# A change to a kernel

A Trainium2 kernel in raw Bass. Each change is traced through the code before it is run; then its result is given, and at the end why.

## The inputs

From the reference program:

~~~python
kernel_name = 'mk_gnn_ffn_d1_gnn_r8_68f33d'
~~~

The reference program's inputs, by name, type and shape:

~~~text
x: float32 [6250, 256]
src: int32 [106250]
dst: int32 [106250]
edge_weight: float32 [106250]
L0_gnn_W: float32 [256, 256]
L0_gnn_a1: float32 [256, 1]
L0_gnn_a2: float32 [256, 1]
L0_ffn_W_fx: float32 [256, 512]
L0_ffn_b_fx: float32 [512]
L0_ffn_W_x: float32 [256, 512]
L0_ffn_b_x: float32 [512]
L0_ffn_W_slice: float32 [64, 64]
L0_ffn_b_slice: float32 [64]
L0_ffn_W_q: float32 [64, 64]
L0_ffn_W_k: float32 [64, 64]
L0_ffn_W_v: float32 [64, 64]
L0_ffn_W_out: float32 [512, 256]
L0_ffn_b_out: float32 [256]
L0_ffn_temperature: float32 [1, 8, 1, 1]
~~~

## The kernel

This version passes the check below. Parts that the changes do not touch are left out, as marked.

~~~python
import numpy as np
from contextlib import ExitStack
import concourse.bass as bass
from concourse import mybir
F32 = mybir.dt.float32
BF16 = mybir.dt.bfloat16
I32 = mybir.dt.int32
U8 = mybir.dt.uint8
ALU = mybir.AluOpType
ACT = mybir.ActivationFunctionType
AX = mybir.AxisListType
P = 128
N = 6250
F = 256
E = 106250
NB = -(-N // P)
TAIL = N - (NB - 1) * P
ECOL = E // P
# ... lines 19 to 26 stand in the diff
T = NT1 + NB * TQ
OV = -(-(E // P + NB) // 2) * 2
PB = TL * P + P
LL = NB * PB + OV * P + (EC - ECOL) * P
SL = 18
RING = SL - 1
CH = 4
GC = 32
HC = GC // 2
RUN = 80
# ... lines 37 to 47 stand in the diff
D = 64
HG = H * G
NP2 = H // 2
GW = F + 1
U = 8
Q = 7
assert NB % Q == 0
EPS = 1e-5
SCALE = float(D) ** -0.5
ds = bass.ds
class Chain:
    def __init__(self, eng, sem):
        self.eng, self.sem, self.n, self.loop, self.per = eng, sem, 0, 0, 0
# ... lines 61 to 70 left out
def build(nc, x, src, dst, ew, W, a1, a2, W_fx, b_fx, W_x, b_x, W_slice, b_slice, W_q, W_k, W_v,
          W_out, b_out, temp, out, gtab, srt, ovs):
    with ExitStack() as ctx:
        def sb(name, shape, dt=F32):
            return ctx.enter_context(nc.sbuf_tensor(name, shape, dt))
        def sem(name):
            return ctx.enter_context(nc.semaphore(name))
        bank = [ctx.enter_context(nc.psum_tensor(f"bank{i}", [P, 512], F32)) for i in range(8)]
        res = sb("res", [P, NB, F])
# ... lines 80 to 82 left out
        srec = sb("srec", [P, 2, T])
        RW = max(SL * GW, 4736)
        SW = max((SL + 1) * P, 2308)
        rows_t = sb("rows", [P, RW])
        rows = rows_t[:, 0:SL * GW].rearrange("p (u w) -> p u w", w=GW)
        S_t = sb("S", [P, SW])
        S = S_t[:, 0:(SL + 1) * P].rearrange("p (u r) -> p u r", r=P)
# ... lines 90 to 97 left out
        carve = Carve(big, NB * GW, 4 * NB * P)
# ... lines 99 to 111 left out
        nti = carve(NB, I32)
        first = carve(NB)
# ... lines 114 to 121 stand in the diff
        lower = carve(P)
        carve = Carve(rows_t, 2056 + 1024, RW)
# ... lines 124 to 129 left out
        carve = Carve(lg[:, :, :].rearrange("p k n -> p (k n)"), 0, 2 * HG)
# ... lines 131 to 136 left out
        carve = Carve(big, 0, NB * GW)
# ... lines 138 to 162 left out
        carve = Carve(rows_t, 0, RW)
# ... lines 164 to 171 left out
        orow = carve(GW)
        oS = carve(P)
        carve = Carve(S_t, 0, SW)
        Wg = carve(2 * GW).rearrange("p (k w) -> p k w", k=2)
        a2b = carve(F)
# ... lines 177 to 183 stand in the diff
        Pm = carve(NP2 * F).rearrange("p (c f) -> p c f", f=F)
# ... lines 185 to 188 left out
        carve = Carve(S_t, 0, SW)
# ... lines 190 to 193 left out
        ident = sb("ident", [P, P])
        ones = sb("ones", [P, P])
# ... lines 196 to 206 left out
        Wxr = srec[:, :, :].rearrange("p t k -> p (t k)")[:, 0:1024].rearrange("p (k m f) -> p k m f", k=2, m=2)
# ... lines 208 to 210 left out
        neededi = sb("neededi", [1, 4, NB], I32)
# ... lines 212 to 218 stand in the diff
        bst = sb("bst", [P, 6])
        bmv = sb("bmv", [P, 2])
        def col(n):
            return bc[:, n:n + 1]
# ... lines 223 to 255 left out
        s_clear = sem("s_clear")
# ... lines 257 to 263 stand in the diff
        s_cnt = sem("s_cnt")
# ... lines 265 to 276 left out
        s_g1 = sem("s_g1")
        s_gr = sem("s_gr")
# ... lines 279 to 283 left out
        s_out = sem("s_out")
        s_run = sem("s_run")
# ... lines 286 to 311 left out
        s_var = sem("s_var")
        s_rs0 = sem("s_rs0")
        s_rs = sem("s_rs")
        s_xn = sem("s_xn")
# ... lines 316 to 318 left out
        s_gx = sem("s_gx")
        s_gt = sem("s_gt")
        s_gd = [sem(f"s_gd{k}") for k in range(4)]
        s_pt = sem("s_pt")
# ... lines 323 to 334 left out
        s_seg = sem("s_seg")
# ... lines 336 to 360 left out
        wloads = []
# ... lines 362 to 375 left out
        LAST = NB - 1
        def turn(n):
            return n % SL
# ... lines 379 to 418 left out
        SEEN = {t: NT1 + i + 1 for i, t in enumerate(built)}
# ... lines 420 to 426 stand in the diff
            i = STEPS.index(c)
            return bound[0:n, i:i + 1]
# ... lines 429 to 435 stand in the diff
            cuts = [lo + (hi - lo) * i // 4 for i in range(5)]
            return [range(cuts[i], cuts[i + 1]) for i in range(4)]
        def run_bank(g):
            return bank[1 + 4 * (g % 2)] if g > G1 else bank[1]
        def quad_at(g):
            return run_bank(g)[:, F:F + P] if g > G1 else run_bank(g)[:, 2 * RUN:2 * RUN + 11 * GC]
        block = ctx.enter_context(nc.Block())
        @block.sync
        def _(sp):
# ... lines 445 to 451 left out
            for k in range(2):
                sp.dma_start(srt[k * LL:k * LL + NB * PB, :].rearrange("(p t) o -> p (t o)", p=P),
# ... lines 454 to 461 stand in the diff
            with sp.Fori(0, NB // 4) as i:
                for k in range(4):
                    store_g(i * 4 + k, k)
# ... lines 465 to 473 stand in the diff
            sp.wait_ge(s_run, 32 * G2)
# ... lines 475 to 477 left out
            sp.wait_ge(s_run, 32 * NG)
# ... lines 479 to 485 left out
            def lists(lo, hi, sem):
# ... lines 487 to 497 left out
            with sp.If_ne(slow, 0):
                sp.wait_ge(s_nov, 1)
                nov = sp.value_load(novi[0:1, 0:1], min_val=1, max_val=OV)
                with sp.Fori(0, nov) as t:
                    sp.wait_ge(s_oadd, t + 1)
                    for k in range(2):
                        sp.dma_start(orec[:, k:k + 1], srt[ds(t * P + (k * LL + NB * PB), P), :]).then_inc(s_orec, 16)
# ... lines 505 to 507 left out
            sp.sem_inc(s_free, 1)
# ... lines 509 to 522 left out
            def store_o(b, k, n=P):
                sp.wait_ge(s_os, b + 1)
                sp.dma_start(out[ds(b * P, n), :], ot[0:n, k, :]).then_inc(s_od[k], 16)
# ... lines 526 to 532 left out
        def _(pool):
# ... lines 534 to 541 left out
            pool.memset(ones[:, :], 1.0).then_inc(s_const, 1)
            pool.memset(ones3[:, :], 1.0).then_inc(s_const, 1)
            def send(g, h):
# ... lines 545 to 551 left out
                pool.sem_inc(s_tick, 1)
# ... lines 553 to 555 left out
            def fetch1(lo, hi):
                for n in range(lo, hi):
                    if n in (0, CH * KA, NB * KA):
                        pool.wait_ge(s_idx, 1 + (n > 0) + (n > CH * KA))
                        pool.sem_inc(s_tick, 1)
                    if n % WG == 0 and n >= SL:
                        pool.wait_ge(s_seg, before(min(n + WG, NT1) - 1))
                        pool.sem_inc(s_tick, 1)
                    pool.indirect_dma_start(
                        rows[:, turn(n), :], None, gtab[:, :],
                        bass.IndirectOffsetOnAxis(ap=ring1[:, n:n + 1], axis=0)).then_inc(s_row[turn(n)], 16)
            for g in range(G1):
                for h in range(2):
                    send(g, h)
            for k in range(4):
# ... lines 571 to 581 stand in the diff
            send(NG - 1, 1)
            fetch1(EARLY + 8, NT1)
            pool.wait_ge(s_slow, 1)
            slow = pool.to_reg(pool.value_load(slowi[0:1, 0:1], min_val=0, max_val=1))
            def scatter(i, k, start=False):
                for n, t in enumerate((packf, ewf)):
                    if n == 1 or not start:
                        pool.wait_ge(s_scat[k], i * 32 * U + n * 16 * U)
                    if n == 1:
                        pool.sem_inc(s_tick, 1)
# ... lines 592 to 594 left out
                    pool.tensor_copy(ring_r[:, k, :], t[:, ds((i * 2 + k) * U, U)]).then_inc(s_stage, 1)
                    pool.wait_ge(s_stage, (i * 2 + k) * 2 + n + 1)
                    pool.sem_inc(s_tick, 1)
# ... lines 598 to 609 left out
            with pool.If_ne(slow, 0):
# ... lines 611 to 615 left out
                with pool.Fori(0, nov) as t:
                    pool.wait_ge(s_oidx, t + 1)
                    pool.sem_inc(s_tick, 1)
# ... lines 619 to 623 left out
            def flag(i, b):
                return pool.to_reg(pool.value_load(neededi[0:1, i, b:b + 1], min_val=0, max_val=1))
            def gather(b):
# ... lines 627 to 633 left out
                for u in range(TS):
                    if freed(b, u) > seen[0]:
                        seen[0] = freed(b, u)
                        pool.wait_ge(s_seg, seen[0])
                        pool.sem_inc(s_tick, 1)
# ... lines 639 to 642 left out
                with pool.If_ne(more, 0):
                    pool.wait_ge(s_seg, freed(b, TS))
                    pool.sem_inc(s_tick, 1)
                    tile(TS, s_more)
                with pool.If_ne(most, 0):
                    pool.wait_ge(s_seg, freed(b, TS + 1))
                    pool.sem_inc(s_tick, 1)
# ... lines 650 to 653 left out
        def _(dve):
# ... lines 655 to 660 left out
            v.memset(res[:, LAST, :], 0.0).then_inc(s_clear, 1)
# ... lines 662 to 692 left out
            def flag(g):
                k = g % 2
                if g >= 2:
                    dve.wait_ge(s_base, g - 1)
                step(v.tensor_tensor(flags4[k][:, :, :, 1:HS],
                                     hib[:, g * GC:(g + 1) * GC].rearrange("p (h j) -> p h j", h=2).unsqueeze(1)
                                     .broadcast_to([P, NB, 2, HC]),
                                     buckets, ALU.is_equal))
                v.tensor_tensor(folded[k], flags4[k][:, :, :, 1:HC // 2 + 1], flags4[k][:, :, :, HC // 2 + 1:HS],
                                ALU.add).then_inc(s_flag, 1)
            def values(g, h):
                k = g % 2
                if g:
                    dve.wait_ge(s_put, g * 2 + h - 1)
                for i, t in enumerate((packf, ewf)):
                    w = vals2[:, i, h * HC:(h + 1) * HC] if g > G1 + 1 else t[:, g * GC + h * HC:g * GC + (h + 1) * HC]
                    m = v.tensor_tensor(hot_v[h][:, :, i, :],
                                        flags4[k][:, :, h, 1:HS].rearrange("p b j -> p j b"),
                                        w.unsqueeze(2).broadcast_to([P, HC, NB]), ALU.mult)
                m.then_inc(s_hv, 1)
            def ranks(g):
                k = g % 2
                dve.wait_ge(s_bs, g + 1)
                if g <= G1 + 1:
                    step(v.tensor_tensor_scan(run, reset, flags[k], 0.0, ALU.mult, ALU.add))
                else:
                    for lo in range(0, 2 * NB, 25):
                        n = min(25, 2 * NB - lo) * HS
                        m = v.tensor_tensor_scan(run[:, lo * HS:lo * HS + n], reset2[:, 0:n], flags[k][:, lo * HS:lo * HS + n],
                                                 0.0, ALU.mult, ALU.add)
                    step(m)
            def counts(g):
                k = g % 2
                if g >= 2:
                    dve.wait_ge(s_tot, g)
                for h in range(2):
                    m = v.tensor_tensor(cntp[k][:, h, :, :],
                                        run4[:, :, h, HC:HS].rearrange("p b o -> p o b").broadcast_to([P, 2, NB]),
                                        flags4[k][:, :, h, 0:1].rearrange("p b o -> p o b").broadcast_to([P, 2, NB]),
                                        ALU.subtract)
                m.then_inc(s_cp, 1)
                v.tensor_tensor(halved(prod, HC), run4[:, :, :, 1:HS], flags4[k][:, :, :, 1:HS], ALU.mult).then_inc(s_prod, 1)
            def quad(g):
                at = rank2 if g > G1 + 1 else rankf[:, g * GC:(g + 1) * GC]
                dve.wait_ge(s_quad, g + 1)
                step(v.tensor_reduce(at, quad_at(g).rearrange("p (q j) -> p j q", j=GC), AX.X, ALU.add))
                if g > G1 + 1:
                    v.tensor_copy(rankf[:, g * GC:(g + 1) * GC], rank2)
            def hot(g, h):
                if g:
                    dve.wait_ge(s_put, g * 2 + h - 1)
                r = rank2[:, h * HC:(h + 1) * HC] if g > G1 + 1 else rankf[:, g * GC + h * HC:g * GC + (h + 1) * HC]
                v.tensor_tensor(hot_s[h], r.unsqueeze(2).broadcast_to([P, HC, RUN]),
                                iota1[:, 0:RUN].unsqueeze(1).broadcast_to([P, HC, RUN]), ALU.is_equal).then_inc(s_hs, 1)
            def place(g):
                k = g % 2
                dve.wait_ge(s_tot, g + 1)
                if g:
                    dve.wait_ge(s_run, g * 32 - 16)
                v.tensor_scalar(idx[:, k, 1:2], bank[2][0:VB, 1:2], edge(TL), floor_of(g), ALU.min, ALU.max)
                for n, at, least in ((G1, 5, KA), (G2, 6, HEAD)):
                    if g == n - 1:
                        v.tensor_scalar(part[0:VB, at:at + 1], bank[2][0:VB, 0:1], edge(least), None, ALU.is_lt)
                v.tensor_scalar(idx[:, 1 - k, 0:1], bank[2][0:VB, 0:1], edge(TL), floor_of(g + 1),
                                ALU.min, ALU.max).then_inc(s_idx0, 1)
            def gate(p):
# ... lines 759 to 788 stand in the diff
            dve.wait_ge(s_wxs, 1)
            tbc = tb[:, :].unsqueeze(2)
# ... lines 791 to 794 left out
            v.tensor_tensor(bxr.rearrange("p (h g) -> p h g", g=G),
                            bank[3][0:3, :].rearrange("p (h g) -> p h g", g=G),
                            bsr[:, :].unsqueeze(1).broadcast_to([3, H, G]), ALU.add).then_inc(s_wxd, 1)
            def bias():
                step(v.tensor_tensor(bxr.rearrange("p (h g) -> p h g", g=G), bxr.rearrange("p (h g) -> p h g", g=G),
                                     tb[0:3, :].unsqueeze(2).broadcast_to([3, H, G]), ALU.mult))
                step(v.tensor_copy(bxh, bxr))
                step(v.tensor_tensor(bxr, bxr, bxh, ALU.subtract))
                step(v.tensor_copy(bxm, bxr))
                step(v.tensor_tensor(bxr, bxr, bxm, ALU.subtract))
                step(v.tensor_scalar(bxf, bxh, pick[:, 0:1], None, ALU.mult))
                step(v.scalar_tensor_tensor(bxf, bxm, pick[:, 1:2], bxf, ALU.mult, ALU.add))
# ... lines 807 to 840 stand in the diff
                v.tensor_copy(low, n)
                v.tensor_scalar(ring, r, 7, None, ALU.logical_shift_right).then_inc(s_idx, 1)
            def decode1(lo, hi, i):
                dve.wait_ge(s_list[i], 32)
                decode(tmpi[:, lo:hi], lof1[:, lo:hi], ring1[:, lo:hi], srec[:, 0, lo:hi], sloti[:, lo:hi])
                dve.wait_ge(s_idx, i + 1)
            def select1(ns):
                for n in ns:
                    if n >= SL:
# ... lines 850 to 856 stand in the diff
                        dve.wait_ge(s_gd[k], 16 * len(range(k, NB, 4)))
                    decode1(0, CH * KA, 0)
                    step(v.tensor_copy(reset2, reset[:, 0:25 * HS]))
                ranks(g)
                pair(g, 0)
# ... lines 862 to 868 stand in the diff
                    step(v.tensor_copy(vals2, packew.rearrange("p (v n) -> p v n", v=2)[:, :, g * GC:(g + 1) * GC]))
                values(g, 0)
                pair(g, 2)
                select1(tiles[1])
                values(g, 1)
                pair(g, 3)
                quad(g)
                hot(g, 0)
# ... lines 877 to 888 stand in the diff
            select1(range(EARLY - SLAG, EARLY + 6))
# ... lines 890 to 914 left out
            with dve.If_ne(slow, 0):
                gstep = Chain(dve, s_gen)
                dve.wait_ge(s_run, 32 * NG)
                dve.wait_ge(s_seg, NT1)
# ... lines 919 to 929 left out
                dve.sem_inc(s_cnt, 1)
# ... lines 931 to 945 left out
                with dve.Fori(0, NB) as b:
# ... lines 947 to 949 left out
                    dve.sem_inc(s_tick, 1)
# ... lines 951 to 956 left out
            with dve.If_ne(slow, 0):
# ... lines 958 to 975 left out
                with dve.Fori(0, nov) as t:
# ... lines 977 to 987 left out
                    v.tensor_tensor(accf[:, ds(off, GW)], accf[:, ds(off, GW)], bank[0][:, 0:GW], ALU.add).then_inc(s_oadd, 1)
                    dve.wait_ge(s_oadd, t + 2)
            step(v.tensor_copy(part[:, :], iota[:, 0:Q]))
            v.tensor_copy(var[:, 0:Q], part[:, :]).then_inc(s_ovd, 1)
            def decode2(c):
                n = min(CH, NB - c * CH) * TQ
                lo = NT1 + c * CH * TQ
                decode(pki[:, 0:n], lof[:, c % 2, 0:n], ring_i[:, c % 2, 0:n], srec[:, 0, lo:lo + n], loi[:, 0:n])
                dve.wait_ge(s_idx, 4 + c)
            def select(b, lo, hi):
                for u in range(lo, hi):
                    n = (b % CH) * TQ + u
                    if S_freed(b, u):
                        dve.wait_ge(s_seg, S_freed(b, u))
                    v.tensor_scalar(S[:, S_slot(b, u), :], iota[:, :], lof[:, b // CH % 2, n:n + 1],
                                    srec[:, 1, NT1 + b * TQ + u:NT1 + b * TQ + u + 1], ALU.is_equal, ALU.mult).then_inc(s_S, 1)
            def feat(b):
                return res[:, ds(b, 1), :].rearrange("p o f -> p (o f)")
            def take(b):
                k = b % 2
                dve.wait_ge(s_seg, done(b, TQ - 1))
                dve.wait_ge(s_ov[k], 16 * (b // 2 + 1))
                v.tensor_tensor(ag[:, :], bank[k][:, 0:GW], ovr[:, k, :], ALU.add).then_inc(s_ev, 1)
# ... lines 1011 to 1018 left out
            def shift(b):
                if b >= 2:
                    dve.wait_ge(*summed(b - 2))
                v.tensor_tensor(heads(lg[:, b % 2, :]), heads(bank[4][:, :]),
                                hm[:, 0, :].unsqueeze(2).broadcast_to([P, H, G]), ALU.subtract).then_inc(s_ls, 1)
            def weights(b):
# ... lines 1025 to 1028 left out
                v.tensor_tensor(w, w, hm[:, 2, :].unsqueeze(2).broadcast_to([P, H, G]), ALU.mult).then_inc(s_sw, 1)
            def gnn(b):
# ... lines 1031 to 1033 left out
                v.scalar_tensor_tensor(col(ZA), col(ZD), -1.0, col(ZD), ALU.mult, ALU.min).then_inc(s_z1, 1)
# ... lines 1035 to 1038 left out
                v.scalar_tensor_tensor(col(LD), col(ZD), 0.0, col(LG), ALU.max, ALU.add).then_inc(s_l2, 1)
# ... lines 1040 to 1048 left out
                dve.sem_inc(s_tick, 1)
                step(v.bn_stats(bst[:, :], feat(b)))
                dve.sem_inc(s_tick, 1)
                step(v.bn_aggr(bmv[:, :], bst[:, :]))
# ... lines 1053 to 1059 stand in the diff
                v.scalar_tensor_tensor(col(NM), bmv[:, 0:1], -1.0, col(RS), ALU.mult, ALU.mult).then_inc(s_rs, 1)
            dve.wait_ge(s_srec[0], 96)
# ... lines 1062 to 1089 left out
            v.reciprocal(nrm[:, 1, :], nrm[:, 0, :]).then_inc(s_mn, 1)
# ... lines 1091 to 1118 left out
            v.tensor_tensor(al[:, :, :], sc, nrm[:, 0, :].unsqueeze(2).broadcast_to([P, NP2, G]),
                            ALU.subtract).then_inc(s_mic, 1)
# ... lines 1121 to 1146 left out
        def _(act):
# ... lines 1148 to 1150 left out
            def guess(n, d, t, v):
                act.wait_ge(s_var, n)
                step(a.activation(t, v, ACT.Ln))
                a.activation(d, t, ACT.Exp, scale=-0.5).then_inc(s_rs0, 1)
            def front(g):
                k = g % 2
                act.wait_ge(s_base, g + 1)
                if g >= 2:
                    act.wait_ge(s_cp, g - 1)
                a.copy(flags4[k][:, :, :, 0], bank[0][:, 0:2 * NB].rearrange("p (b h) -> p b h", h=2)).then_inc(s_bs, 1)
            def runs_out(g):
                k = g % 2
                act.wait_ge(s_put, g * 2 + 2)
# ... lines 1164 to 1175 stand in the diff
                if p >= 2:
                    act.wait_ge(s_gm, (p - 1) * 2)
                a.copy(xT1[:, p % 2, 0:w], bank[6][:, 0:w]).then_inc(s_pc, 1)
# ... lines 1179 to 1202 stand in the diff
                            act.wait_ge(s_pd[k], 16 * (i // 2))
                        a.copy(ovr[:, k, :], bank[6 + k][:, 0:GW]).then_inc(s_evac, 1)
# ... lines 1205 to 1211 left out
            front(1)
# ... lines 1213 to 1215 left out
            act.wait_ge(s_w, 16 * len(wloads))
            for i in range(3):
# ... lines 1218 to 1230 stand in the diff
                    pair(g, i)
            for g in range(G1 + 1, NG):
                runs_out(g - 1)
                for i, ns in enumerate(share(g, LAG)):
                    evac(ns)
                    if i == 0 and g + 1 < NG:
# ... lines 1237 to 1239 left out
            def main(b):
                act.wait_ge(s_z1, b + 1)
                a.activation(col(EX), col(ZA), ACT.Exp).then_inc(s_l1, 1)
                act.wait_ge(s_l1, b * 2 + 1)
                a.activation(col(LG), col(EX), ACT.Ln, bias=1.0).then_inc(s_l1, 1)
                if b:
                    act.wait_ge(s_x1, b)
                a.activation(pos[:, :], ag[:, 0:F], ACT.Relu, scale=col(RI)).then_inc(s_rel, 1)
                act.wait_ge(s_l2, b + 1)
                a.activation(neg[:, :], neg[:, :], ACT.Exp, scale=col(LD)).then_inc(s_ex, 1)
                if b:
                    crossed(b - 1)
                if b >= 2:
# ... lines 1253 to 1260 stand in the diff
                             bias=col(NM), scale=col(RS)).then_inc(s_xn, 1)
# ... lines 1262 to 1268 left out
            def expo(b):
                act.wait_ge(s_ls, b + 1)
                a.activation(lg[:, b % 2, :], lg[:, b % 2, :], ACT.Exp).then_inc(s_le, 1)
# ... lines 1272 to 1292 left out
            act.sem_inc(s_nacc, 1)
            act.wait_ge(*summed(LAST))
            act.wait_ge(s_mn, 1)
            for c in range(2, NP2):
                m = a.activation(Mn[:, c, :], bank[3][:, (c % 2) * F:(c % 2 + 1) * F], ACT.Identity, bias=zcol[:, 0:1],
                                 scale=nrm[:, 1, c:c + 1])
# ... lines 1299 to 1307 left out
            a.activation(al[:, :, :], al[:, :, :], ACT.Exp, scale=SCALE).then_inc(s_mia, 1)
            act.wait_ge(s_mid, 7)
            a.copy(Pm[:, 2:4, :], bank[7][:, :].rearrange("p (c f) -> p c f", f=F)).then_inc(s_ma, 1)
            def load(b, k, first):
                if not first:
                    act.wait_ge(s_o, b - 1)
                a.copy(stg[:, k, :].rearrange("p (c n) -> p c n", n=P), swt[:, :, ds(b * P, P)]).then_inc(s_wl, 1)
# ... lines 1315 to 1321 left out
        def _(pe):
            def mm(o, l, r, start=True, stop=True):
                return nc.tensor.matmul(o, l, r, start=start, stop=stop, skip_group_check=True)
            def above(g):
                k = g % 2
                pe.wait_ge(s_flag, g + 1)
                if g:
                    pe.wait_ge(s_bs, g)
                for j in range(HC // 2):
                    m = mm(bank[0][:, 0:VB], lowerb, folded[k][:, :, :, j], j == 0, j == HC // 2 - 1)
                m.then_inc(s_base, 1)
            def quads(g):
                pe.wait_ge(s_prod, g + 1)
                if g:
                    pe.wait_ge(s_out, g if g <= G1 else g - 1)
                o = quad_at(g)
                wide = o.shape[-1]
                for n in range(0, NB * GC, wide):
                    w = min(wide, NB * GC - n)
                    m = mm(o[:, 0:w], identb, prod[:, n:n + w], n == 0, n + wide >= NB * GC)
                m.then_inc(s_quad, 1)
            def put(g, h, lo=0, hi=HC):
                if lo == 0:
                    pe.wait_ge(s_hv, g * 2 + h + 1)
                    pe.wait_ge(s_hs, g * 2 + h + 1)
                for j in range(lo, hi):
                    m = mm(run_bank(g)[0:VB, h * RUN:(h + 1) * RUN], hot_v[h][:, j, :, :].rearrange("p v b -> p (v b)"),
                           hot_s[h][:, j, :], j == 0, j == HC - 1)
                if hi == HC:
                    m.then_inc(s_put, 1)
# ... lines 1352 to 1354 left out
            def total(g):
                k = g % 2
                fresh = g == 0
                pe.wait_ge(s_cp, g + 1)
                if g:
                    pe.wait_ge(s_idx0, g + 1)
                if not fresh:
                    add(1, 2, 1 - k, 1)
                if fresh:
                    for i in range(2):
                        mm(bank[2][0:VB, 0:2], identb[0:VB, 0:VB], startb[0:VB, i, :], i == 0, False)
# ... lines 1366 to 1378 stand in the diff
                for k, b in enumerate(blocks(p)):
                    if b >= 4:
                        pe.wait_ge(s_gt, b - 3)
# ... lines 1382 to 1396 stand in the diff
                        b = i - NB
                        pe.wait_ge(s_back[b % 3], 16 * (b // 3 + 1))
# ... lines 1399 to 1409 stand in the diff
                t.then_inc(s_wxt, 1)
            pe.wait_ge(s_wxc, 3)
            for c in range(NP2):
                for k in range(2):
# ... lines 1414 to 1430 stand in the diff
                above(g + 1)
                pair(g, 1)
                pair(g, 2)
                pair(g, 3)
# ... lines 1435 to 1441 stand in the diff
                quads(g)
                total(g)
                if g + 1 < NG:
                    above(g + 1)
                segment1(tiles[1])
                put(g, 0)
# ... lines 1448 to 1454 left out
            nc.tensor.transpose(bank[0][0:1, 2 * P:3 * P], part[:, 0:1], ident[:, :]).then_inc(s_longt, 1)
# ... lines 1456 to 1458 left out
            with pe.If_ne(slow, 0):
                pe.wait_ge(s_cnt, 1)
                mm(bank[0][:, 0:NB], lower, cnt[:, :])
                mm(bank[0][:, 64:64 + NB], ones[:, :], cnt[:, :]).then_inc(s_pre, 1)
                pe.wait_ge(s_nov, 1)
                nov = pe.value_load(novi[0:1, 0:1], min_val=1, max_val=OV)
                mm(bank[0][0:NB, 128:129], ctf[0:1, :], ones[0:1, 0:1]).then_inc(s_ctc, 1)
# ... lines 1466 to 1471 left out
                with pe.Fori(0, nov) as t:
# ... lines 1473 to 1475 left out
                    mm(bank[0][:, 0:GW], oS, orow).then_inc(s_oseg, 1)
            pe.wait_ge(s_zs, 1)
            pe.wait_ge(s_need, 1)
            pe.wait_ge(s_out, NG)
# ... lines 1480 to 1484 left out
            def segment(b, lo, hi):
                for u in range(lo, hi):
# ... lines 1487 to 1495 left out
                    m = mm(bank[b % 2][:, 0:GW], S[:, S_slot(b, u), :], rows[:, slot(b, u), :], u == 0, u == TQ - 1)
                    if u in MARKS:
                        m.then_inc(s_seg, 1)
            def spin(n, at):
# ... lines 1500 to 1506 stand in the diff
                    t.then_inc(s_rt, 1)
            def logits(b):
                if b:
                    pe.wait_ge(s_ls, b)
                mm(bank[4][:, :], ones3[:, :], P3[:, :], True, False)
# ... lines 1512 to 1650 left out
~~~

## The check

Each version is built for the chip and then run in the instruction-level simulator with its race detector on. The run must end, and the outputs must be finite and agree with the reference within bounds. A version can fail by a data race, a semaphore race, a deadlock, NaN or inf, wrong values, a read of memory that it has not written, or a refusal by the build. The simulator fills memory that was never written with NaN and refuses most reads of bytes that still belong to an earlier tile.

## Change 1, to the kernel above

~~~diff
--- before.py
+++ after.py
@@ -19,8 +19,9 @@
 EREST = E - ECOL * P
 EC = -(-(ECOL + 1) // 32) * 32
 TL = 19
-KA = 3
-HEAD = 2 * KA
+KS = (2, 4)
+KA = KS[0]
+HEAD = sum(KS)
 NT1 = NB * HEAD
 TS = TL - 2 - HEAD
 TQ = TS + 2
@@ -37,11 +38,13 @@
 NG = EC // GC
 HS = HC + 1
 VB = 2 * NB
-G1 = 6
+G1 = 5
 G2 = 12
-PER = 6
+PER = 5
+FIRST = 7
+CUT = 14
 NPAIR = -(-NB // 2)
-assert (G1 - 1) * PER >= NPAIR + 3
+assert FIRST + G1 * PER >= NPAIR + 3
 WG = 3
 H = 8
 G = 64
@@ -114,8 +117,7 @@
         limit = carve(NB)
         jump = carve(NB)
         st6 = carve(6 * NB).rearrange("p (b s) -> p b s", s=6)
-        mean = carve(NB)
-        var, lnv, rstd, nmr, nwt = carve(NB), carve(NB), carve(NB), carve(NB), carve(NB)
+        var, lnv, rstd, std, nrs, nwt = carve(NB), carve(NB), carve(NB), carve(NB), carve(NB), carve(NB)
         carve = Carve(rows_t, 0, RW)
         mask = carve(EC // 4, U8)
         onesb = carve(EC // 2, BF16)
@@ -177,7 +179,7 @@
         xT1 = carve(4 * F).rearrange("p (q f) -> p q f", q=2)
         carve = Carve(rows_t, 0, 2056)
         Gt = carve(4 * GW).rearrange("p (k w) -> p k w", k=4)
-        xn1 = carve(4 * F).rearrange("p (k f) -> p k f", k=4)
+        scr = carve(F)
         carve = Carve(rows_t, 0, RW)
         Wfx = carve(2 * HG).rearrange("p (k n) -> p k n", k=2)
         Wo = carve(NP2 * F).rearrange("p (c f) -> p c f", f=F)
@@ -212,7 +214,7 @@
         idx = sb("idx", [VB, 2, 2], I32)
         ctcol = sb("ctcol", [NB, 1])
         part = sb("part", [P, Q])
-        sm = sb("sm", [P, 2, 4])
+        sm = sb("sm", [P, 2, 8])
         hm = sb("hm", [P, 3, H])
         RI, ZD, ZA, EX, LG, LD, VA, LV, RS, NW, NM = range(11)
         bc = sb("bc", [P, 11])
@@ -257,7 +259,12 @@
         s_zero = sem("s_zero")
         s_edge = sem("s_edge")
         s_zdma = sem("s_zdma")
-        s_x = sem("s_x")
+        s_x = [sem(f"s_xl{k}") for k in range(2)]
+        s_v1 = sem("s_v1")
+        s_q1 = sem("s_q1")
+        s_r1 = sem("s_r1")
+        s_wm = sem("s_wm")
+        s_wmd = sem("s_wmd")
         s_w = sem("s_w")
         s_dve = sem("s_dve")
         s_act = sem("s_act")
@@ -420,7 +427,14 @@
         def blocks(p):
             return [b for b in (2 * p, 2 * p + 1) if b < NB]
         def turn_of(g, i):
-            return (g - 2) * PER + i
+            return FIRST + (g - 1) * PER + i
+        def tile_of(n):
+            if n < NB * KS[0]:
+                i, u = divmod(n, KS[0])
+                return i, u, u == KS[0] - 1
+            i, u = divmod(n - NB * KS[0], KS[1])
+            return NB + i, u, u == KS[1] - 1
+        parts = ((0, 2 * FIRST), (2 * FIRST, NB))
         support_bank = (3, 4, 5, 7)
         STEPS = (0, KA, HEAD, TL - 2, TL - 1, TL)
         def edge(c, n=VB):
@@ -429,7 +443,11 @@
         def floor_of(g):
             return edge(0 if g < G1 else KA if g < G2 else HEAD)
         EARLY = NT1 - 14
-        early = {g: tuple(max(0, EARLY * (g - G1 - 1 + i)) // (NG - G1 - 1) for i in range(2)) for g in range(G1, NG)}
+        def begun(g):
+            if g <= CUT:
+                return max(0, NB * KA * (g - G1 - 1)) // (CUT - G1 - 1)
+            return NB * KA + (EARLY - NB * KA) * (g - CUT) // (NG - CUT)
+        early = {g: (begun(g), begun(g + 1)) for g in range(G1, NG)}
         LAG, SLAG = 9, 5
         def share(g, late):
             lo, hi = (max(0, n - late) for n in early[g])
@@ -454,8 +472,9 @@
                              zeros[:, 0:NB * PB // P]).then_inc(s_zdma, 16)
             for d, s in wloads:
                 sp.dma_start(d, s).then_inc(s_w, 16)
-            sp.dma_start(res[:, 0:LAST, :], x[0:LAST * P, :].rearrange("(b p) f -> p b f", p=P)).then_inc(s_x, 16)
-            sp.dma_start(res[0:TAIL, LAST, :], x[LAST * P:N, :]).then_inc(s_x, 16)
+            for k, (lo, hi) in enumerate(((0, parts[0][1]), (parts[0][1], LAST))):
+                sp.dma_start(res[:, lo:hi, :], x[lo * P:hi * P, :].rearrange("(b p) f -> p b f", p=P)).then_inc(s_x[k], 16)
+            sp.dma_start(res[0:TAIL, LAST, :], x[LAST * P:N, :]).then_inc(s_x[1], 16)
             def store_g(b, k):
                 sp.wait_ge(s_gt, b + 1)
                 sp.dma_start(gtab[ds(b * P, P), :], Gt[:, k, :]).then_inc(s_gd[k], 16)
@@ -465,9 +484,10 @@
             store_g(LAST, 0)
             def heads(i, lo, hi, sem):
                 for k in range(2):
-                    d = srec[:, k, (i * NB + lo) * KA:(i * NB + hi) * KA].rearrange("p (b t) -> p b t", t=KA)
+                    n, at = KS[i], sum(KS[0:i])
+                    d = srec[:, k, NB * at + lo * n:NB * at + hi * n].rearrange("p (b t) -> p b t", t=n)
                     a = srt[k * LL + lo * PB:k * LL + hi * PB, :].rearrange("(b q) o -> b (q o)", q=PB)
-                    sp.dma_start(d, a[:, i * KA * P:(i + 1) * KA * P].rearrange("b (p t) -> p b t", t=KA)).then_inc(sem, 16)
+                    sp.dma_start(d, a[:, at * P:(at + n) * P].rearrange("b (p t) -> p b t", t=n)).then_inc(sem, 16)
             sp.wait_ge(s_run, 32 * G1)
             heads(0, 0, CH, s_list[0])
             heads(0, CH, NB, s_list[1])
@@ -571,11 +591,11 @@
                 pool.wait_ge(s_gd[k], 16 * len(range(k, NB, 4)))
             for g in range(G1 + 1, NG):
                 lo, hi = early[g]
-                fetch1(lo, lo + 9)
+                fetch1(lo, lo + 8)
                 send(g - 1, 0)
-                fetch1(lo + 9, lo + 13)
+                fetch1(lo + 8, lo + 11)
                 send(g - 1, 1)
-                fetch1(lo + 13, hi)
+                fetch1(lo + 11, hi)
             fetch1(EARLY, EARLY + 4)
             send(NG - 1, 0)
             fetch1(EARLY + 4, EARLY + 8)
@@ -759,30 +779,39 @@
                 if not 0 <= p < NPAIR:
                     return
                 bs = blocks(p)
-                n, q, k = len(bs), p % 2 * 2, bs[0] % 4
+                n, q, k = len(bs), p % 2 * 4, bs[0] % 4
                 dve.wait_ge(s_gx, bs[-1] + 1)
-                v.tensor_scalar(sm[:, 0:n, q + 1:q + 2], sm[:, 0:n, q:q + 1], 1.0, None, ALU.add).then_inc(s_g1, 1)
+                v.tensor_scalar(sm[:, 0:n, q + 1:q + 2], sm[:, 0:n, q:q + 1], 1.0, None, ALU.add)
+                v.scalar_tensor_tensor(sm[:, 0:n, q + 2:q + 3], sm[:, 0:n, q:q + 1], 1.0,
+                                       std[:, bs[0]:bs[0] + n].unsqueeze(2), ALU.add, ALU.mult).then_inc(s_g1, 1)
                 for b in bs:
                     if b >= 4:
                         dve.wait_ge(s_gd[b % 4], b // 4 * 16)
                 dve.wait_ge(s_g1, p + 1)
-                v.reciprocal(Gt[:, k:k + n, F:GW], sm[:, 0:n, q + 1:q + 2]).then_inc(s_gr, n)
+                v.reciprocal(Gt[:, k:k + n, F:GW], sm[:, 0:n, q + 1:q + 2])
+                v.reciprocal(sm[:, 0:n, q + 3:q + 4], sm[:, 0:n, q + 2:q + 3]).then_inc(s_gr, n)
             def pair(g, i):
                 if g <= G1:
                     gate(turn_of(g, i) - 2)
+            def centre():
+                dve.wait_ge(s_wm, 1)
+                for k in range(2):
+                    m = v.scalar_tensor_tensor(Wg[:, k, 0:F], bank[1][:, 0:F], -1.0 / F, Wg[:, k, 0:F], ALU.mult, ALU.add)
+                m.then_inc(s_wmd, 1)
             flag(0)
             flag(1)
             ranks(0)
             counts(0)
+            centre()
             for h in range(2):
                 values(0, h)
             quad(0)
             for h in range(2):
                 hot(0, h)
-            flag(2)
-            dve.wait_ge(s_w, 16 * len(wloads))
+            place(0)
+            dve.wait_ge(s_wmd, 1)
             for k in range(2):
-                step(v.tensor_tensor_reduce(xn1[:, k, :], Wg[:, k, 0:F], a2b, 1.0, 0.0, ALU.mult, ALU.add,
+                step(v.tensor_tensor_reduce(scr, Wg[:, k, 0:F], a2b, 1.0, 0.0, ALU.mult, ALU.add,
                                             accum_out=Wg[:, k, F:GW]))
             step(v.tensor_scalar(tb[:, :], tb[:, :], 0.1, 5.0, ALU.max, ALU.min))
             step(v.reciprocal(tb[:, :], tb[:, :]))
@@ -807,34 +836,46 @@
                 v.scalar_tensor_tensor(P3[:, :], bxr, pick[:, 2:3], bxf, ALU.mult, ALU.add).then_inc(s_p3, 1)
             def stats(b, view):
                 return v.bn_stats(st6[:, ds(b, 1), :].rearrange("p o s -> p (o s)"), view)
-            def norm_stats():
-                v.tensor_tensor(mean[:, :], st6[:, :, 1], st6[:, :, 4], ALU.add)
-                step(v.tensor_tensor(var[:, :], st6[:, :, 1], st6[:, :, 4], ALU.subtract))
-                step(v.scalar_tensor_tensor(var[:, :], var[:, :], 0.25, var[:, :], ALU.mult, ALU.mult))
-                step(v.tensor_tensor(nwt[:, :], st6[:, :, 2], st6[:, :, 5], ALU.add))
-                step(v.scalar_tensor_tensor(var[:, :], nwt[:, :], 1.0 / F, var[:, :], ALU.mult, ALU.add))
-                step(v.tensor_scalar(var[:, :], var[:, :], EPS, None, ALU.add))
-                v.tensor_scalar(nwt[:, :], var[:, :], 1.0, None, ALU.mult).then_inc(s_var, 1)
-                dve.wait_ge(s_rs0, 1)
-                step(v.tensor_tensor(nwt[:, :], var[:, :], rstd[:, :], ALU.mult))
-                step(v.tensor_tensor(nwt[:, :], nwt[:, :], rstd[:, :], ALU.mult))
-                step(v.tensor_scalar(nwt[:, :], nwt[:, :], -0.5, 1.5, ALU.mult, ALU.add))
-                step(v.tensor_tensor(rstd[:, :], rstd[:, :], nwt[:, :], ALU.mult))
-                v.scalar_tensor_tensor(nmr[:, :], mean[:, :], -0.5, rstd[:, :], ALU.mult, ALU.mult).then_inc(s_rs, 1)
-            dve.wait_ge(s_x, 32)
-            with dve.Fori(0, NB // Q) as i:
-                for q in range(Q):
-                    stats(i * Q + q, res[:, ds(i * Q + q, 1), :].rearrange("p o f -> p (o f)"))
+            def spread(i):
+                lo, hi = parts[i]
+                t, u, w = st6[:, lo:hi, :], var[:, lo:hi], nwt[:, lo:hi]
+                step(v.tensor_tensor(u, t[:, :, 1], t[:, :, 4], ALU.subtract))
+                step(v.scalar_tensor_tensor(u, u, 0.25, u, ALU.mult, ALU.mult))
+                step(v.tensor_tensor(w, t[:, :, 2], t[:, :, 5], ALU.add))
+                step(v.scalar_tensor_tensor(u, w, 1.0 / F, u, ALU.mult, ALU.add))
+                v.tensor_scalar(u, u, EPS, None, ALU.add).then_inc(s_v1, 1)
+            def scales(i):
+                lo, hi = parts[i]
+                u, w, r = var[:, lo:hi], nwt[:, lo:hi], rstd[:, lo:hi]
+                dve.wait_ge(s_q1, i + 1)
+                step(v.tensor_tensor(w, u, r, ALU.mult))
+                step(v.tensor_tensor(w, w, r, ALU.mult))
+                step(v.tensor_scalar(w, w, -0.5, 1.5, ALU.mult, ALU.add))
+                step(v.tensor_tensor(r, r, w, ALU.mult))
+                v.tensor_tensor(std[:, lo:hi], u, r, ALU.mult)
+                step(v.tensor_scalar(nrs[:, lo:hi], r, -1.0, None, ALU.mult))
+                dve.sem_inc(s_r1, 1)
+            def measure(lo, hi):
+                for b in range(lo, hi):
+                    m = stats(b, res[:, b, :])
+                return m
+            dve.wait_ge(s_x[0], 16)
+            step(measure(*parts[0]))
+            spread(0)
+            dve.wait_ge(s_x[1], 32)
+            at = parts[1][0]
+            for n in range(FIRST):
+                gate(n - 2)
+                if n == 1:
+                    scales(0)
+                if at < NB:
+                    m = measure(at, min(NB, at + 7))
+                    at += 7
+                    if at >= NB:
+                        step(m)
+                        spread(1)
+            scales(1)
             step(v.tensor_copy(part[:, 0:1], iota[:, 0:1]))
-            norm_stats()
-            place(0)
-            ranks(1)
-            counts(1)
-            for h in range(2):
-                values(1, h)
-            quad(1)
-            for h in range(2):
-                hot(1, h)
             def decode(r, low, ring, rows_, n):
                 step(v.tensor_copy(r, rows_))
                 step(v.tensor_scalar(n, r, P - 1, None, ALU.bitwise_and))
@@ -850,7 +891,7 @@
                         dve.wait_ge(s_seg, before(n))
                     v.tensor_scalar(S[:, turn(n), :], iota[:, :], lof1[:, n:n + 1], srec[:, 1, n:n + 1],
                                     ALU.is_equal, ALU.mult).then_inc(s_S, 1)
-            for g in range(2, NG):
+            for g in range(1, NG):
                 tiles = share(g, SLAG) if g >= G1 else [()] * 4
                 if g == G1 + 1:
                     for k in range(4):
@@ -862,7 +903,8 @@
                 counts(g)
                 if g + 1 < NG:
                     flag(g + 1)
-                place(g - 1)
+                if g > 1:
+                    place(g - 1)
                 pair(g, 1)
                 select1(tiles[0])
                 if g > G1 + 1:
@@ -877,12 +919,11 @@
                 select1(tiles[2])
                 pair(g, 4)
                 hot(g, 1)
-                pair(g, 5)
                 if g == 4:
                     bias()
                 if g == G1 + 1:
                     decode1(CH * KA, NB * KA, 1)
-                if g == G1 + 8:
+                if g == CUT - 1:
                     decode1(NB * KA, NT1, 2)
                 select1(tiles[3])
             place(NG - 1)
@@ -1053,7 +1094,7 @@
                 v.tensor_scalar(col(VA), bmv[:, 1:2], EPS, None, ALU.add).then_inc(s_var, 1)
                 if b < LAST - 1:
                     select(b + 2, 0, 5)
-                dve.wait_ge(s_rs0, b + 2)
+                dve.wait_ge(s_rs0, b + 1)
                 step(v.scalar_tensor_tensor(col(NW), col(VA), col(RS), col(RS), ALU.mult, ALU.mult))
                 step(v.tensor_scalar(col(NW), col(NW), -0.5, 1.5, ALU.mult, ALU.add))
                 step(v.tensor_tensor(col(RS), col(RS), col(NW), ALU.mult))
@@ -1164,12 +1205,11 @@
                 if g >= 2:
                     act.wait_ge(s_run, g * 32 - 32)
                 a.copy(runs[k], run_bank(g)[0:VB, 0:2 * RUN]).then_inc(s_out, 1)
-            def xnorm(p):
-                for b in blocks(p):
-                    if p >= 2:
-                        act.wait_ge(s_pt, p - 1)
-                    a.activation(xn1[:, b % 4, :], res[:, b, :], ACT.Identity,
-                                 bias=nmr[:, b:b + 1], scale=rstd[:, b:b + 1]).then_inc(s_xn, 1)
+            def guess1(i):
+                lo, hi = parts[i]
+                act.wait_ge(s_v1, i + 1)
+                step(a.activation(lnv[:, lo:hi], var[:, lo:hi], ACT.Ln))
+                a.activation(rstd[:, lo:hi], lnv[:, lo:hi], ACT.Exp, scale=-0.5).then_inc(s_q1, 1)
             def crossed1(p):
                 w = len(blocks(p)) * F
                 act.wait_ge(s_pt, p + 1)
@@ -1179,24 +1219,26 @@
             def gate(p):
                 for k, b in enumerate(blocks(p)):
                     act.wait_ge(s_gm, b + 1)
+                    act.wait_ge(s_r1, 1 + (b >= parts[1][0]))
                     if p >= 2:
                         act.wait_ge(s_gr, (p - 1) * 2)
-                    a.activation(sm[:, k, p % 2 * 2:p % 2 * 2 + 1], bank[support_bank[b % 4]][:, F:GW], ACT.Exp,
-                                 scale=-1.0).then_inc(s_gx, 1)
+                    a.activation(sm[:, k, p % 2 * 4:p % 2 * 4 + 1], bank[support_bank[b % 4]][:, F:GW], ACT.Exp,
+                                 scale=nrs[:, b:b + 1]).then_inc(s_gx, 1)
             def gated(p):
-                for b in blocks(p):
+                for k, b in enumerate(blocks(p)):
                     act.wait_ge(s_gr, b + 1)
                     a.activation(Gt[:, b % 4, 0:F], bank[support_bank[b % 4]][:, 0:F], ACT.Identity, bias=zcol[:, 0:1],
-                                 scale=Gt[:, b % 4, F:GW]).then_inc(s_gt, 1)
-            def pair(g, i):
-                n = turn_of(g, i)
-                for work, p in ((crossed1, n - 1), (gated, n - 3), (gate, n - 2), (xnorm, n + 1)):
+                                 scale=sm[:, k, p % 2 * 4 + 3:p % 2 * 4 + 4]).then_inc(s_gt, 1)
+            def step1(n):
+                for work, p in ((crossed1, n), (gated, n - 3), (gate, n - 1)):
                     if 0 <= p < NPAIR:
                         work(p)
+            def pair(g, i):
+                step1(turn_of(g, i))
             def evac(ns):
                 for n in ns:
-                    if n % KA == KA - 1:
-                        i = n // KA
+                    i, u, last = tile_of(n)
+                    if last:
                         k = i % 2
                         act.wait_ge(s_seg, n + 1)
                         if i >= 2:
@@ -1218,13 +1260,15 @@
                 m = a.copy(bxc3[:, :, i], bxc[:, :])
             m.then_inc(s_wxc, 1)
             runs_out(0)
-            front(2)
-            guess(1, rstd[:, :], lnv[:, :], nwt[:, :])
-            act.wait_ge(s_rs, 1)
-            xnorm(0)
-            for g in range(2, G1 + 1):
+            for n in range(FIRST):
+                if n == 1:
+                    guess1(0)
+                step1(n)
+            guess1(1)
+            for g in range(1, G1 + 1):
                 pair(g, 0)
-                runs_out(g - 1)
+                if g > 1:
+                    runs_out(g - 1)
                 pair(g, 1)
                 front(g + 1)
                 for i in range(2, PER):
@@ -1253,8 +1297,8 @@
                     expo(b - 2)
                 step.n = 1
                 step.loop = b
-                guess(b + 2, col(RS), col(LV), col(VA))
-                act.wait_ge(s_rs, b + 2)
+                guess(b + 1, col(RS), col(LV), col(VA))
+                act.wait_ge(s_rs, b + 1)
                 if b >= 3:
                     act.wait_ge(*summed(b - 3))
                 a.activation(xn[:, b % 3, :], res[:, b, :], ACT.Identity,
@@ -1366,13 +1410,15 @@
                 add(0, 2, k, 0)
                 add(0, 1, k, 1).then_inc(s_tot, 1)
             def cross1(p):
-                pe.wait_ge(s_xn, blocks(p)[-1] + 1)
+                last = blocks(p)[-1]
+                k = int(last >= parts[1][0])
+                pe.wait_ge(s_x[k], 16 * (k + 1))
                 if p:
                     pe.wait_ge(s_pc, p)
                 for k, b in enumerate(blocks(p)):
                     for c in range(2):
                         t = nc.tensor.transpose(bank[6][:, k * F + c * P:k * F + (c + 1) * P],
-                                                xn1[:, b % 4, c * P:(c + 1) * P], ident[:, :])
+                                                res[:, b, c * P:(c + 1) * P], ident[:, :])
                 t.then_inc(s_pt, 1)
             def support(p):
                 pe.wait_ge(s_pc, p + 1)
@@ -1382,15 +1428,16 @@
                     o = bank[support_bank[b % 4]][:, 0:GW]
                     mm(o, xT1[:, p % 2, k * F:k * F + P], Wg[:, 0, :], True, False)
                     mm(o, xT1[:, p % 2, k * F + P:(k + 1) * F], Wg[:, 1, :], False, True).then_inc(s_gm, 1)
-            def pair(g, i):
-                n = turn_of(g, i)
+            def step1(n):
                 if n < NPAIR:
                     cross1(n)
                 if 0 <= n - 1 < NPAIR:
                     support(n - 1)
+            def pair(g, i):
+                step1(turn_of(g, i))
             def segment1(ns):
                 for n in ns:
-                    i, u = divmod(n, KA)
+                    i, u, last = tile_of(n)
                     if u == 0 and i >= 2:
                         pe.wait_ge(s_evac, i - 1)
                     if u == 0 and i >= NB:
@@ -1399,11 +1446,14 @@
                         mm(bank[6 + i % 2][:, 0:GW], ident[:, :], back[b % 3], True, False)
                     pe.wait_ge(s_row[turn(n)], 16 * turns(n))
                     pe.wait_ge(s_S, n + 1)
-                    mm(bank[6 + i % 2][:, 0:GW], S[:, turn(n), :], rows[:, turn(n), :], u == 0 and i < NB, u == KA - 1).then_inc(s_seg, 1)
+                    mm(bank[6 + i % 2][:, 0:GW], S[:, turn(n), :], rows[:, turn(n), :], u == 0 and i < NB, last).then_inc(s_seg, 1)
             pe.wait_ge(s_dve, 2)
             above(0)
             above(1)
             pe.wait_ge(s_w, 16 * len(wloads))
+            for k in range(2):
+                m = mm(bank[1][:, 0:F], ones[:, :], Wg[:, k, 0:F], k == 0, k == 1)
+            m.then_inc(s_wm, 1)
             for k in range(2):
                 for c in range(NP2):
                     t = nc.tensor.transpose(bank[6 + k][:, c * P:(c + 1) * P], Wxr[:, k, c // 2, (c % 2) * P:(c % 2 + 1) * P], ident[:, :])
@@ -1414,17 +1464,15 @@
                     mm(bank[4 + k][:, c * P:(c + 1) * P], WxT[:, c, k * P:(k + 1) * P], Ws2[:, :])
                 m = mm(bank[3][0:3, c * P:(c + 1) * P], bxc3[:, c, :], Ws2[:, :])
             m.then_inc(s_wxs, 1)
+            pe.wait_ge(s_wmd, 1)
             quads(0)
             total(0)
             put(0, 0)
             put(0, 1)
-            above(2)
             pe.wait_ge(s_wxd, 1)
-            quads(1)
-            total(1)
-            put(1, 0)
-            put(1, 1)
-            for g in range(2, G1 + 1):
+            for n in range(FIRST):
+                step1(n)
+            for g in range(1, G1 + 1):
                 pair(g, 0)
                 quads(g)
                 total(g)
@@ -1435,7 +1483,6 @@
                 put(g, 0)
                 pair(g, 4)
                 put(g, 1)
-                pair(g, 5)
             for g in range(G1 + 1, NG):
                 tiles = share(g, LAG)
                 segment1(tiles[0])
@@ -1500,7 +1547,7 @@
                 for _ in range(n):
                     mm(bank[at][:, 0:P], ident[:, :], ident[:, :])
             def cross(b):
-                pe.wait_ge(s_xn, b + NB + 1)
+                pe.wait_ge(s_xn, b + 1)
                 for c in range(2):
                     t = nc.tensor.transpose(bank[6][:, c * P:(c + 1) * P], xn[:, b % 3, c * P:(c + 1) * P], ident[:, :])
                 if b + 2 > LAST:
~~~

### Trace

1. Hunks in order.
- Constants: `KS = (2, 4)`, KA 3→2, HEAD stays 6. G1 6→5, PER 5, FIRST 7, CUT 14.
- Carves: `mean`/`nmr` go, `std`/`nrs` come (six NB columns before and after). `xn1` 4F becomes `scr` F. `sm` widens to 8.
- Semaphores: `s_x` becomes a pair. New: `s_v1`, `s_q1`, `s_r1`, `s_wm`, `s_wmd`.
- Helpers: `turn_of`, `tile_of`, `parts`, `begun`/`early`.
- SP: x loaded in two parts; `heads` uses KS.
- Pool: fetch splits 8/11.
- DVE: `gate` adds two columns of `sm`; `centre` subtracts column means of Wg using bank 1; `spread`/`scales`/`measure` replace `norm_stats`; the group loop starts at 1; the per-block waits on `s_rs0` move down by one.
- ACT: `guess1` replaces `xnorm`; `gate` and `gated` take new scales; `step1`.
- PE: `cross1` transposes raw `res`; the sum of Wg goes to bank 1; the loop starts at 1; `segment1` uses `tile_of`.

2. Algebra. Is normalising after the matmul exact? Σ(x−m)W = Σx(W−colmean W). `centre` adds −1/F times the ones-product of both k halves, and the a2 column is taken from the centred Wg after `dve.wait_ge(s_wmd, 1)`. The gate uses exp(scale·logit) with `nrs` = −rstd. Features are scaled by 1/((1+e)·std) with std = var·rstd, which is rstd·sigmoid. Values close.

3. Removed wait: `dve.wait_ge(s_w, ...)` is gone, while Wg, a2b and tb come by DMA. PE waits `s_w` in full before the product carrying `s_wm`, and `centre` waits `s_wm`. Order passes through PE. Bank 1 is read by `centre`; PE waits `s_wmd` before `quads(0)`. Closed.

4. Statistics. NB = 49, parts (0,14), (14,49). `measure(0,14)` waits `s_x[0]` 16; the second part waits 32. Trips n=0..4 measure 14–20, 21–27, 28–34, 35–41, 42–48, then `spread(1)` at n=4. `guess1(0)` stands before ACT `step1(1)`, and `scales(0)` is in DVE n=1. ACT `gate(0)` at n=1 waits `s_r1` 1, which DVE gives after `s_q1` 1. `gate(7)` at turn 8 has b=14 and waits `s_r1` 2, given by `scales(1)` before the loop g=1. No cycle.

5. Pipeline. Step n on PE: `cross1(n)` needs `s_pc` n (ACT step n−1); `support(n-1)` with b=2n−1 needs `s_gt` 2n−4, from `gated(n-3)` in ACT step n. That needs `s_gr` 2n−4, from DVE `gate(n-3)` at DVE step n−1, whose `s_gx` comes from ACT step n−2. At n=6: `gated(3)` needs `s_gr` 8, from DVE n=5. Middle n=10: `gated(7)` needs 16, from `pair(1,2)` on DVE. Last: `turn_of(5,4)` = 31, so `gated(24)` runs at n=27 (g=5, i=0). Closes without a hang.

6. `sm` reuse. Column q+3 of pair p is read by `gated(p)` at ACT step p+3. DVE `gate(p+2)` rewrites it after `s_gx` from ACT `gate(p+2)`, later in that same ACT step. The Trainium skill gives ScalarE a strict FIFO queue, so the read is ahead. The operands are fp32 SBUF columns, legal for both engines. Closed.

7. Group chain at g=1. `ranks(1)` has `s_bs` 2 from `front(1)`; `counts(1)` releases `quads(1)`; `flag(2)` waits `s_base` 1; `above(2)` then feeds `front(2)`. `place(0)` was run early and `if g > 1` avoids a second call. Closed.

8. Early fetch ranges. NB·KA = 98; `begun(6)`=0, `begun(7)`=98//8=12, `begun(14)`=98. Steps are 12 or 13, above 11; later steps about 15. `decode1(NB * KA, NT1, 2)` at g=13 precedes the fetch of n=98 at g=14; its list waits `s_run` 384, reached by send(11,1), which Pool issues at g=12. Closed.

9. G1 also steers banks: `bank[1 + 4 * (g % 2)] if g > G1 else bank[1]`. Before: g=6 → bank 1, g=7 → bank 5, g=8 → bank 1. After: g=5 → bank 1 (5 is not above G1) and g=6 → bank[1+0] = bank 1, g=7 → bank 5. Two consecutive groups now share bank 1 at the switch. Does a wait cover that?
The only drain wait on PE is `pe.wait_ge(s_out, g if g <= G1 else g - 1)`. For g=6 it asks `s_out` ≥ 5, which is runs_out(0)..runs_out(4). Group 5's result, in `bank[1][0:98, 0:160]`, is copied by `runs_out(5)`, the sixth increment. It is not waited for.

10. Does anything else order `runs_out(5)` before the writes of group 6? The first writes are `quads(6)` to bank 1 columns 256–383 and `put(6,0)` to `bank[1][0:98, 0:80]`, bytes that `runs_out(5)` reads.
- `put(6,0)` waits `s_hv` 13 and `s_hs` 13. `values(6,0)` and `hot(6,0)` wait `s_put` 11, a PE event.
- `ranks(6)` waits `s_bs` 7, from `front(6)`, issued by ACT in g=5, ahead of `runs_out(5)`.
- `above(7)` waits `s_flag` 8 and `s_bs` 7, the same `front(6)`.
- `total(6)` waits `s_cp` 7 and `s_idx0` 7; `place(5)` waits `s_tot` 6 and `s_run` 144, within the sends of group 4.
- `decode1(0, ...)` waits a list behind `s_run` 160, again groups 0–4.
- PE tiles at g=6: `share(6, 9)` is 0..3 with cuts 0,0,1,2,3, so `segment1` before `put(6,0)` runs only n=0 and takes no `s_evac` wait (i=0). Its row comes from `fetch1(0, 8)`, issued before `send(5, 0)`.
No path carries `s_out` 6 to PE before `put(6,0)`.

11. On the other side, `runs_out(5)` waits `s_put` 12 and `s_run` 128, neither tied to `put(6,0)`. The ACT read and PE write of `bank[1][0:98, 0:80]` are therefore unordered. The Trainium skill's PSUM page also says that a TensorE write and a ScalarE read in the same bank and quadrant at once collide, even at disjoint columns, so `quads(6)` is exposed too. In time the copy probably goes first, since DVE is held at g=6 by gtab stores and a list DMA, so values may be right; the missing order remains.

12. Other switch points: g=7 uses bank 5, also a support bank for b%4==2. `quads(7)` waits `s_out` 6, after `runs_out(5)`, which follows `gated(24)` on ACT. Closed. Group 8 on bank 1 waits `s_out` 7, `runs_out(6)`. Only 5→6 is open.

13. Weighing: the normalisation rewrite, semaphores and pipeline hold. An odd G1 breaks the alternation of banks 1 and 5 while `quads` still waits one drain too few. A race detector that follows semaphores should report PE writing bank 1 against ACT's `runs_out(5)`. Forecast: a data race in PSUM.

Verdict before the run: it fails with a data race (chance of passing: 7 in 100).

### Result

The version failed with a data race.

~~~text
PsumBankConflict: PSUM bank conflict (core 0): PE WRITE(bank1) and the earlier Activation READ(bank1) both use PSUM bank 1, partitions 0-31, and nothing orders them: the earlier instruction is Activation instruction #145 and engine PE is only synchronized with Activation instructions through #144.
Prior Instruction I-12066 : ACT TensorCopy wait:S[s_run]>=128 out=[dt.float32@big_set+11736:[[25088, 98], [1, 160]]] in=[dt.float32@bank1_set:[[512, 98], [1, 160]]]  update:S[s_out]++1
Current Instruction I-14744 :  PE Matmult wait:S[s_out]>=5 out=[dt.float32@bank1_set+256:[[512, 128], [1, 128]]] in=[dt.bfloat16@big_set+21192:[[50176, 128], [1, 128]], dt.bfloat16@lg_set+128:[[2048, 128], [1, 128]]] start_tensor_calc=True stop_tensor_calc=False tile_size=(128, 128) tile_position=(0, 0) 
~~~

## Trying a fix

Steps 9 and 10 found it. PE's Matmult into `bank1_set+256`, waiting `s_out` ≥ 5, is `quads(6)`; Activation #145, reading 160 columns after `s_run` ≥ 128, is `runs_out(5)`. The repair needs six drains at G1 + 1; the wait leaves every later bank assignment alone.

~~~diff
--- before.py
+++ after.py
@@ -1378,5 +1378,5 @@
                 pe.wait_ge(s_prod, g + 1)
                 if g:
-                    pe.wait_ge(s_out, g if g <= G1 else g - 1)
+                    pe.wait_ge(s_out, g if g <= G1 + 1 else g - 1)
                 o = quad_at(g)
                 wide = o.shape[-1]
~~~

`quads(6)` now waits for `s_out` 6, so it and `put(6, 0)` follow `runs_out(5)`. That copy needs only `s_put` 12 and `s_run` 128, both reached without PE's group 6, so no cycle forms. DVE's `quad(6)` read follows through `s_quad`. Groups from 7 on alternate banks and keep one drain of slack. The remaining risk is a second fault behind the first, in the left-out slot helpers or overlaid carves under the new KS split. Chance of passing: 77 in 100.

The patched version failed with a data race.

~~~text
RaceCondition: Single-core race (core 0)
READ(bc) without proper synchronization with prior op WRITE(bc) which is Activation instruction #434, but this READ is only synchronized with Activation instructions through #433.
Prior Instruction I-12780 : ACT Activation wait:S[s_var]>=1 out=[dt.float32@bc_set+7:[[11, 128], [1, 1]]] in=[dt.float32@bc_set+6:[[11, 128], [1, 1]], 0, 1, 0] func=ActivationFunctionType.Ln  update:S[s_act]++1
Current Instruction I-12782 : ACT Activation wait:S[s_act]>=2 out=[dt.float32@bc_set+8:[[11, 128], [1, 1]]] in=[dt.float32@bc_set+7:[[11, 128], [1, 1]], 0, -0.5, 0] func=ActivationFunctionType.Exp  update:S[s_rs0]++1
~~~

### A second try, on top of the first

The first fault is gone: no bank 1 conflict is reported and the run now reaches the per-block ACT code. A second fault, which the first one hid, shows there. In `guess(b + 1, col(RS), col(LV), col(VA))` at b = 0, the `Ln` writes `bc` column 7 and raises `s_act`, and the `Exp` reads that column after waiting only for `s_act` ≥ 2. `main` restarts the chain with `step.n = 1`, the single step of the old `guess(1, ...)`. The change runs `guess1` twice, each with one `step`, so `s_act` is already 2 before block 0 and the wait is met without instruction #434. Every later block is likely one short as well. The repair has to supply the true base, 2. That keeps both half-range estimates and their ordering.

~~~diff
--- before.py
+++ after.py
@@ -1296,5 +1296,5 @@
                 if b >= 2:
                     expo(b - 2)
-                step.n = 1
+                step.n = 2
                 step.loop = b
                 guess(b + 1, col(RS), col(LV), col(VA))
~~~

With base 2, block 0 waits for `s_act` ≥ 3, which only its own `Ln` can supply after the two steps of `guess1`; later blocks rise by the same one. No wait asks for an increment that never comes, so this adds no hang. The printed DVE steps of block 0 before `s_var` ran without a report, which speaks for their base. The risk is a left-out absolute count on ACT after `main`, or another stale count later in the run. Chance of passing: 80 in 100.

The patched version passed the check.

The passing run confirms both patches together; the first was also run without the second, and the bank conflict was gone. The patched version was not run on a chip. Both cure their faults. The first gives up any overlap of `quads(6)` with `runs_out(5)`; with an even G1 its wait would be stricter than needed. That later blocks were one short rests on the left-out `Chain` body, and the try says likely.

## Why change 1 failed

A wait that lags one drain is sound only if adjacent groups use different banks or quadrants, or something else orders the last drain before the next group's writes. Before the change, with G1=6, the parity fitted: group 6 waited for six drains and group 7 took bank 5.

The rule comes from the message and the Trainium skill's PSUM page; there a collision of the two engines raises an error and corrupts data. A chip is exposed whenever the two overlap; how often they would was not measured.

The second fault has its own rule: a wait for at least a count proves nothing about an instruction issued after the counted ones, whose increment the count does not need. A hard-coded base for a chain must therefore equal the steps already taken. The single `guess` before `main` made `step.n = 1` right until the change.

The trace in hindsight. Step 9 decided the first fault, with step 10 excluding other paths. The message names `quads(6)`, the write that step 11 listed as "exposed too".

Step 13 is false where it says that "the normalisation rewrite, semaphores and pipeline hold". The trace did not count the calls of `step` in `guess1` against `step.n = 1` in `main`. The run of the first try showed the resulting race in block 0, and the patched version passed with the base at 2.

Step 9's "only drain wait on PE" holds for the group loops alone: `pe.wait_ge(s_out, NG)` stands after them, too late to order this pair. Step 11's remark that the copy "probably goes first" is a timing guess. Step 10's `s_idx0` wait and the sends lean partly on left-out lines.

To carry over. When a constant that ends one phase changes, recompute each bank choice taken by parity at the boundary, and check that the wait there covers the last reader of the bank chosen. Also recount chained steps against any hard-coded counter when a helper's number of calls changes.
